# A change to a kernel

A Trainium2 kernel in raw Bass. Each change is traced through the code before it is run; then its result is given, and at the end why.

## The inputs

The reference program's inputs, by name, type and shape:

~~~text
L0_attn_x: float32 [4, 1024, 128]
L0_attn_Wq: float32 [128, 128]
L0_attn_Wk: float32 [128, 128]
L0_attn_Wv: float32 [128, 128]
L0_attn_Wo: float32 [128, 128]
L0_ffn_w_router: float32 [8, 128]
L0_ffn_w_gate: float32 [8, 352, 128]
L0_ffn_w_up: float32 [8, 352, 128]
L0_ffn_w_down: float32 [8, 128, 352]
~~~

## The kernel

This version passes the check below. Parts that the changes do not touch are left out, as marked.

~~~python
from contextlib import ExitStack
import numpy as np
import concourse.bass as bass
from concourse import mybir
ALU = mybir.AluOpType
ACT = mybir.ActivationFunctionType
AX = mybir.AxisListType
F32 = mybir.dt.float32
BF16 = mybir.dt.bfloat16
U32 = mybir.dt.uint32
I32 = mybir.dt.int32
P = 128
B, S, D = 4, 1024, 128
JT = S // P
HJ = JT // 2
NHB = 2 * B
NT = B * JT
H, DH = 16, 8
HG = 4
NG = B * H // HG
GB = H // HG
NPART = 3
SROWS = NPART * NPART * DH
VA = DH + 1
E, I = 8, 352
ST = 256
SJ = ST // P
TOP = 2
TB = 4
FT = 40
IC = [(0, 128), (128, 128), (256, I - 256)]
WCOL = 2 * I + 3 * P
EPS = 1e-6
LN_EPS = 1e-5
BIG = 3.0e38
QH = 512
QKCLIP = 5.0
SHIFT = (1.0 + 2.0 * (DH - 1) * QKCLIP * QKCLIP) / (2.0 * DH ** 0.5)
NIT = NG // 2
STEPS = 2 * 2 * JT
FFN0 = 2
FK = 8
NFFN = FT // FK
GU = 3 * FK
X_AT = (0, 3, 7, 11, 15, 18, 22, 26)
Y_AT = (5, 8, 12, 16, 20, 23, 27, 31)
GU_AT = {x + 1 + c: 3 * k + c for k, x in enumerate(X_AT) for c in range(3)}
class Stage:
    def __init__(self, lo, hi, qkv=(), wo=(), logits=(), ffn=False, late=None):
        self.lo, self.hi, self.ffn, self.carry, self.last = lo, hi, ffn, lo > 0, hi == NIT
        self.qkv, self.wo, self.late, self.logits = qkv, wo, late, logits
        uses = [(8 * n + 9, "o", n) for n in range(3)]
        if self.carry:
            uses += [(1, "o", 3)]
        uses += [(st + 1, "logits", 1 + i) for i, st in enumerate(logits)]
        for i, (offset, steps, parts) in enumerate(qkv):
            uses += [(steps[0], "vT", i)] + [(st, "qkv", (i, j)) for j, st in enumerate(steps[1:])]
            uses += [(st, "part", (i, t)) for t, st in enumerate(parts)]
        for i, (offset, at, proj) in enumerate(wo):
            uses += [(at, "aT", i), (proj, "proj", i)]
        if ffn:
            uses += [(st, "x", k) for k, st in enumerate(X_AT)] + [(st, "y", k) for k, st in enumerate(Y_AT)]
        uses.sort(key=lambda u: u[0])
        self.uses = [u[1:] for u in uses]
        self.at = {st: [i for i, u in enumerate(uses) if u[0] == st] for st in range(STEPS)}
        fills = sorted([(q[1][0] - 1, "vT", i, q[0]) for i, q in enumerate(qkv)]
                       + [(w[1] - 1, "aT", i, w[0]) for i, w in enumerate(wo)])
        self.nfill = len(fills)
        self.fill = {f[0]: f[1:] for f in fills}
        self.filling = {(kind, i): n for n, (_, kind, i, _) in enumerate(fills)}
    def use(self, kind, n=0):
        return self.uses.index((kind, n))
STAGES = [
    Stage(0, 1, logits=(6, 10, 12), late=20),
    Stage(1, 2, qkv=((1, (2, 3, 4, 5, 6), (12, 14, 15)), (2, (12, 13, 14, 16, 18), (24, 26, 27))), late=28),
    Stage(2, 6, qkv=((2, (2, 4, 6, 10, 13), (19, 21, 24)),), wo=((-2, 28, 30),), ffn=True, late=26),
    Stage(6, 7, wo=((-2, 28, 30),), ffn=True, late=24),
    Stage(7, 8, wo=((-2, 2, 4), (-1, 26, 27))),
]
SPLIT_ACT = {1: "squares", 3: "roots", 5: "first", 7: "second"}
SPLIT_DVE = {2: "sums", 4: "time", 6: "rest", 8: "last"}
HEAD_USES = [("vT", 0)] + [("qkv", j) for j in range(HJ)] + [("part", t) for t in range(NPART)]
RANK_AT = 19
HEAD_HB = 2
TAIL_USES = [("o", 3), ("aT", 0), ("proj", 0)]
K_SINH = 14
OUT_AT = (14, 19, 27)
EPI = ((0, 2 * JT), (2 * JT, 3 * JT), (3 * JT, 3 * JT + HJ), (3 * JT + HJ, NT))
def factorial(n):
    return 1.0 if n < 2 else n * factorial(n - 1)
def block_program(nc, x, wqkv, wo, wr, wpack, out):
    assert FT % FK == 0 and FT * ST >= TOP * B * S + E * (ST - 1) - ST + 1
    x_d = x.rearrange("b (p j) d -> b p j d", j=JT)
    out_d = out.rearrange("b (p j) d -> b p j d", j=JT)
    qk_d = nc.dram_tensor("qk_parts", (2, B, GB, NPART, DH * HG, S), BF16, kind="Internal").ap()
    v_d = nc.dram_tensor("v_aug", (B, GB, P, JT, HG * VA), F32, kind="Internal").ap()
    xs_d = nc.dram_tensor("expert_in", (FT * ST, D), F32, kind="Internal").ap()
    ys_d = nc.dram_tensor("expert_out", (FT * ST, D), F32, kind="Internal").ap()
    xs_rows = xs_d.rearrange("(f p j) d -> f p j d", p=P, j=SJ)
    ys_rows = ys_d.rearrange("(f p j) d -> f p j d", p=P, j=SJ)
    with ExitStack() as ctx:
        def sb(name, shape, dt=F32):
            return ctx.enter_context(nc.sbuf_tensor(name, shape, dt))
        def sem(name):
            return ctx.enter_context(nc.semaphore(name))
        ps = ctx.enter_context(nc.psum_tensor("ps", [P, 8, 512], F32))
        x_all = sb("x_all", [P, B, JT, D])
        xn_all = sb("xn_all", [P, B, JT, D])
        v_all = sb("v_all", [P, B, JT, D])
        attn = sb("attn", [P, NIT, 2, JT, HG * DH])
        wproj = sb("wproj", [P, NHB, HJ, D])
        osb = sb("osb", [P, QH])[:]
        th = sb("th", [P, 2, ST])[:]
        ga = sb("ga", [P, 2, ST])[:]
        rows4 = sb("rows4", [P, HJ, D])[:]
        rT = sb("rT", [P, QH])[:]
        xsT = sb("xsT", [P, ST])[:]
        stats = sb("stats", [P, JT, 6])
        mv = sb("mv", [P, NT, 2])
        ident = sb("ident", [P, P])
        identb = sb("identb", [P, P], BF16)
        tri = sb("tri", [P, P])
        ones = sb("ones", [P, P])
        wqkv_s = sb("wqkv_s", [P, 3 * D])
        wo_s = sb("wo_s", [P, D])
        wr_s = sb("wr_s", [P, E])
        col = {n: sb("c_" + n, [P, B, JT]) for n in (
            "sd", "rstd", "ss", "x0", "z", "zp", "m", "r", "a", "ln", "d", "d0", "dd", "q", "dn",
            "dne", "rec", "sc", "v0", "w1", "w2")}
        slot = [sb(f"slot{k}", [P, NT], U32) for k in range(TOP)]
        tile_expert = sb("tile_expert", [1, FT], I32)
        qk = sb("qk", [P, HJ, 2 * D])
        rest = sb("rest", [P, HJ, 2 * D])
        qss = sb("qss", [P, 2 * HJ * GB, HG])
        parts = sb("parts", [P, NPART, HJ, 2 * D], BF16)
        partT = sb("partT", [P, NPART, 2, HJ * P], BF16)
        vbuf = sb("vbuf", [P, GB, HJ, HG * VA])
        qst = [sb(f"qst{k}", [SROWS, HG, S], BF16) for k in range(2)]
        kst = [sb(f"kst{k}", [SROWS, HG, S], BF16) for k in range(2)]
        vst = [sb(f"vst{k}", [P, JT, HG * VA]) for k in range(2)]
        ex = sb("ex", [P, 2, HG, QH])
        orec = sb("orec", [P, HJ, HG])
        w_ex = [sb(f"w_ex{k}", [P, WCOL]) for k in range(TB)]
        xs_s = [sb(f"xs_s{k}", [P, SJ, D]) for k in range(TB)]
        ys_s = [sb(f"ys_s{k}", [P, SJ, D]) for k in range(TB)]
        hT = sb("hT", [P, 2, 3, ST])
        tiny = {n: sb("t_" + n, [P, NT]) for n in ("m1", "m2", "r1", "r2", "dm", "em", "s1")}
        iota_e = sb("iota_e", [P, E])
        iota_n = sb("iota_n", [P, B * S // ST])
        iota_t = sb("iota_t", [1, FT])
        cnt = {n: sb("n_" + n, [P, E]) for n in ("n", "tl", "ct", "off")}
        one8 = sb("one8", [P, E * NT])
        vsq = w_ex[0][:, 0:S].rearrange("p (j d) -> p j d", d=D)
        xnT, zeros = w_ex[1][:, 0:S], w_ex[2][:, 0:1024]
        rt = {n: wproj[:].rearrange("p a j d -> p (a j d)")[:, 256 * i:256 * (i + 1)] for i, n in enumerate(
            ("logit", "eq", "oh1", "l2", "oh2", "mask", "tot", "incl", "excl", "rk", "s1p", "cmp", "tail"))}
        te = lambda n: rt[n].rearrange("p (t e) -> p t e", e=E)
        et = lambda n: rt[n].rearrange("p (e t) -> p e t", e=E)
        ni = iota_n.shape[1]
        esq = rest[:].rearrange("p j n -> p (j n)").rearrange("p (t d) -> p t d", d=D)
        cmp16 = rt["cmp"][:, 0:E * ni].rearrange("p (e i) -> p e i", e=E)
        rest_r = wproj[:].rearrange("p a j d -> p (a j d)")[0:1, 3328:]
        cmpt = rest_r[:, 0:FT * E].rearrange("p (f e) -> p f e", e=E)
        tef = rest_r[:, FT * E:FT * E + FT]
        def bank(n, dt=F32):
            return ps[:, n, :] if dt == F32 else ps[:, n, :].bitcast(dt)
        O_BANK, GU_BANK, LENT = 4, 5, 7
        names = """consts x_loaded w_loaded zeros_set zero_filled vbuf_ones
            stats_ready mv_ready sd_ready rstd_ready xn_ready clipped vsq_ready ss_ready
            xnT_psum xnT_ready head_logits logits_read
            chain_dve chain_act router_dve mask_ready rank_psum exp_dm slots_ready experts_ready scattered
            rows_ready lent_written lent_read qksq_ready qkss_ready q0_ready comp0
            p0_ready rest_ready p1_ready p2_ready part_stored v_stored
            scores_ready exp_done pv_done o_free o_rec
            gu_psum tanh_done gate_done h_ready
            norm2_ready norm_ready epi_dve fss_ready x0_ready y_added out_ready out_stored""".split()
        s = {n: sem(n) for n in names}
        stack_loaded = [sem(f"stack_loaded{k}") for k in range(2)]
        tile_loaded = [sem(f"tile_loaded{k}") for k in range(TB)]
        y_stored = [sem(f"y_stored{k}") for k in range(TB)]
        y_back = [sem(f"y_back{b}") for b in range(B)]
        NSTACK = 1 + NPART + 1
        def affine(i, a, c):
            return i * a + c
        def lent_base(sg, it):
            before = HEAD_HB * len(HEAD_USES) + sum(len(t.uses) * (t.hi - t.lo) for t in STAGES if t.hi <= sg.lo)
            return lambda c: affine(it, len(sg.uses), before - sg.lo * len(sg.uses) + c)
        def rows_base(sg, it):
            before = HEAD_HB + sum(t.nfill * (t.hi - t.lo) for t in STAGES if t.hi <= sg.lo)
            return lambda c: affine(it, sg.nfill, before - sg.lo * sg.nfill + c)
        LENT_ALL = HEAD_HB * len(HEAD_USES) + sum(len(t.uses) * (t.hi - t.lo) for t in STAGES)
        ROWS_ALL = HEAD_HB + sum(t.nfill * (t.hi - t.lo) for t in STAGES)
        def run(eng, body):
            for sg in STAGES:
                if sg.hi - sg.lo == 1:
                    body(sg, sg.lo)
                else:
                    with eng.Fori(sg.lo, sg.hi) as it:
                        body(sg, it)
        block = ctx.enter_context(nc.Block())
        @block.sync
        def _(sp):
            for k in range(TB):
                sp.sem_inc(y_stored[k], 16)
            sp.dma_start(x_all[:, 0], x_d[0]).then_inc(s["x_loaded"], 16)
            sp.dma_start(wqkv_s[:], wqkv).then_inc(s["w_loaded"], 16)
            sp.dma_start(wr_s[:], wr).then_inc(s["w_loaded"], 16)
            sp.dma_start(wo_s[:], wo).then_inc(s["w_loaded"], 16)
            for b in range(1, B):
                sp.wait_ge(s["x_loaded"], 16 * b)
                sp.dma_start(x_all[:, b], x_d[b]).then_inc(s["x_loaded"], 16)
            def store_v(b, half):
                sp.dma_start(v_d.rearrange("b g p (a j) n -> b a p g (j n)", a=2)[b, half],
                             vbuf[:].rearrange("p g j n -> p g (j n)")).then_inc(s["v_stored"], 16)
            def store_part(b, half, t):
                dst = qk_d.rearrange("w b g t n (a s) -> w b t a g n s", a=2)
                for w in range(2):
                    sp.dma_start(dst[w, b, t, half], partT[:, t, w, :]).then_inc(s["part_stored"], 16)
            def load_stack(g, par):
                k_rows = qk_d.rearrange("w b g t n s -> w (b g) (t n) s").rearrange("w g (tc h) s -> w g tc (h s)", h=HG)
                q_rows = qk_d.rearrange("w b g t (c h) s -> w (b g) t c (h s)", h=HG)
                sp.dma_start(kst[par][:].rearrange("r h s -> r (h s)"),
                             k_rows[1, bass.ds(g, 1)].to_broadcast((NPART, NPART * DH, HG * S))
                             ).then_inc(stack_loaded[par], 16)
                for r in range(NPART):
                    rows = slice(NPART * DH * r, NPART * DH * (r + 1))
                    sp.dma_start(qst[par][rows].rearrange("r h s -> r (h s)"),
                                 q_rows[0, g, r:r + 1].to_broadcast((NPART, DH, HG * S))
                                 ).then_inc(stack_loaded[par], 16)
                sp.dma_start(vst[par][:].rearrange("p j n -> p (j n)"),
                             v_d.rearrange("b g p j n -> (b g) p (j n)")[g]).then_inc(stack_loaded[par], 16)
            def load_tile(f, k):
                e = sp.value_load(tile_expert[0:1, bass.ds(f, 1)], min_val=0, max_val=E - 1)
                sp.dma_start(w_ex[k][:], wpack[e]).then_inc(tile_loaded[k], 16)
                sp.dma_start(xs_s[k][:], xs_rows[f]).then_inc(tile_loaded[k], 16)
            for hb in range(HEAD_HB):
                use = lambda kind, n: hb * len(HEAD_USES) + HEAD_USES.index((kind, n)) + 1
                sp.wait_ge(s["lent_read"], use("qkv", HJ - 1))
                store_v(hb // 2, hb % 2)
                for t in range(NPART):
                    sp.wait_ge(s["lent_read"], use("part", t))
                    store_part(hb // 2, hb % 2, t)
            sp.wait_ge(s["part_stored"], 16 * 2 * NPART * HEAD_HB)
            sp.wait_ge(s["v_stored"], 16 * HEAD_HB)
            load_stack(0, 0)
            load_stack(1, 1)
            sp.wait_ge(s["zeros_set"], 1)
            flat = xs_d.rearrange("(p r) d -> p (r d)", p=P)
            for i in range(flat.shape[1] // 1024):
                sp.dma_start(flat[:, 1024 * i:1024 * (i + 1)], zeros).then_inc(s["zero_filled"], 16)
            def iteration(sg, it):
                lent = lent_base(sg, it)
                for st in range(STEPS):
                    if st == 1 and sg.carry:
                        sp.wait_ge(s["pv_done"], it * 4)
                        load_stack(it * 2 + 1, 1)
                    if sg.ffn and st in Y_AT:
                        k = Y_AT.index(st)
                        sp.wait_ge(s["lent_read"], lent(sg.use("y", k) + 1))
                        f = affine(it, FK, k - FFN0 * FK)
                        sp.dma_start(ys_rows[f], ys_s[k % TB][:]).then_inc(y_stored[k % TB], 16)
                        if sg.hi < FFN0 + NFFN or k < FK - TB:
                            load_tile(affine(it, FK, k - FFN0 * FK + TB), k % TB)
                    for i, (offset, steps, parts_at) in enumerate(sg.qkv):
                        hb = it + offset
                        if st == steps[-1]:
                            sp.wait_ge(s["lent_read"], lent(sg.use("qkv", (i, HJ - 1)) + 1))
                            store_v(hb // 2, hb % 2)
                        if st in parts_at:
                            t = parts_at.index(st)
                            sp.wait_ge(s["lent_read"], lent(sg.use("part", (i, t)) + 1))
                            store_part(hb // 2, hb % 2, t)
                    if st == sg.late:
                        sp.wait_ge(s["pv_done"], it * 4 + 2)
                        if sg.qkv:
                            sp.wait_ge(s["part_stored"], affine(it, 32 * NPART, 3 * 32 * NPART))
                            sp.wait_ge(s["v_stored"], affine(it, 16, 3 * 16))
                        load_stack(it * 2 + 2, 0)
                if sg.hi == FFN0:
                    sp.wait_ge(s["experts_ready"], 1)
                    sp.wait_ge(s["scattered"], 16 * TOP * NT)
                    for k in range(TB):
                        load_tile(k, k)
            run(sp, iteration)
            for b in range(B):
                sp.wait_ge(s["out_ready"], b + 1)
                sp.dma_start(out_d[b], x_all[:, b]).then_inc(s["out_stored"], 16)
            sp.wait_ge(s["out_stored"], 16 * B)
        @block.gpsimd
        def _(pool):
            g = nc.gpsimd
            c = s["consts"]
            g.memset(ident[:], 0.0).then_inc(c, 1)
            g.memset(identb[:], 0.0).then_inc(c, 1)
            g.memset(tri[:], 1.0).then_inc(c, 1)
            g.memset(ones[:], 1.0).then_inc(c, 1)
            g.memset(one8[:], 1.0).then_inc(c, 1)
            pool.wait_ge(c, 5)
            eye = dict(compare_op=ALU.not_equal, fill=1.0, base=0, pattern=[[-1, P]], channel_multiplier=1)
            g.affine_select(out=ident[:], in_=ident[:], **eye).then_inc(c, 1)
            g.affine_select(out=identb[:], in_=identb[:], **eye).then_inc(c, 1)
            g.affine_select(out=tri[:], in_=tri[:], compare_op=ALU.is_gt, fill=0.0, base=0, pattern=[[1, P]],
                            channel_multiplier=-1).then_inc(c, 1)
            g.iota(iota_e[:], [[-1, E]], base=E, channel_multiplier=0,
                   allow_small_or_imprecise_dtypes=True).then_inc(c, 1)
            g.iota(iota_n[:], [[ST, iota_n.shape[1]]], base=0, channel_multiplier=0,
                   allow_small_or_imprecise_dtypes=True).then_inc(c, 1)
            g.iota(iota_t[:], [[1, FT]], base=0, channel_multiplier=0,
                   allow_small_or_imprecise_dtypes=True).then_inc(c, 1)
            g.memset(vbuf[:], 1.0).then_inc(s["vbuf_ones"], 1)
            g.memset(zeros, 0.0).then_inc(s["zeros_set"], 1)
            for b in range(1, B):
                pool.wait_ge(s["clipped"], b + 1)
                pool.wait_ge(s["ss_ready"], b)
                v = v_all[:, b, :, 1:]
                g.tensor_tensor(vsq[:, :, 1:], v, v, ALU.mult).then_inc(s["vsq_ready"], 1)
            pool.wait_ge(s["slots_ready"], TOP)
            pool.wait_ge(s["zero_filled"], 16 * (FT * ST * D // P // 1024))
            rows = xn_all[:].rearrange("p b j d -> p (b j) d")
            for t in range(NT):
                for k in range(TOP):
                    g.indirect_dma_start(xs_d, bass.IndirectOffsetOnAxis(ap=slot[k][:, t:t + 1], axis=0),
                                         rows[:, t, :], None).then_inc(s["scattered"], 16)
            for k in range(TB):
                pool.wait_ge(y_stored[k], 16 + 16 * FT // TB)
            pool.wait_ge(s["scattered"], 16 * TOP * NT)
            for t in range(NT):
                for k, dst in ((0, xn_all), (1, v_all)):
                    g.indirect_dma_start(dst[:].rearrange("p b j d -> p (b j) d")[:, t, :], None, ys_d,
                                         bass.IndirectOffsetOnAxis(ap=slot[k][:, t:t + 1], axis=0)
                                         ).then_inc(y_back[t // JT], 16)
        @block.scalar
        def _(act):
            A = nc.scalar.activation
            def number(n, t0, t1):
                return col[n][:].rearrange("p b j -> p (b j)")[:, t0:t1]
            def deviation(t0, t1):
                act.wait_ge(s["mv_ready"], t1 // JT)
                A(number("sd", t0, t1), mv[:, t0:t1, 1], ACT.Sqrt, bias=LN_EPS).then_inc(s["sd_ready"], 1)
            def log_map(part, group, t0, t1):
                if part == "x0":
                    act.wait_ge(s["ss_ready"], t1 // JT)
                    A(number("x0", t0, t1), number("ss", t0, t1), ACT.Sqrt, bias=1.0 + EPS).then_inc(s["chain_act"], 1)
                elif part == "roots":
                    act.wait_ge(s["chain_dve"], 13 * group + 3)
                    A(number("r", t0, t1), number("m", t0, t1), ACT.Sqrt).then_inc(s["chain_act"], 1)
                    act.wait_ge(s["chain_dve"], 13 * group + 7)
                    A(number("dn", t0, t1), number("q", t0, t1), ACT.Sqrt).then_inc(s["chain_act"], 1)
                else:
                    act.wait_ge(s["chain_dve"], 13 * group + 8)
                    A(number("ln", t0, t1), number("a", t0, t1), ACT.Ln).then_inc(s["chain_act"], 1)
            deviation(0, JT)
            act.wait_ge(s["clipped"], 1)
            A(vsq[:, :, 1:], v_all[:, 0, :, 1:], ACT.Square).then_inc(s["vsq_ready"], 1)
            for part in ("x0", "roots", "log"):
                log_map(part, 0, 0, JT)
            def split(part, hb):
                if part == "squares":
                    A(rest[:], qk[:], ACT.Square).then_inc(s["qksq_ready"], 1)
                elif part == "roots":
                    act.wait_ge(s["qkss_ready"], hb + 1)
                    A(qss[:], qss[:], ACT.Sqrt, bias=1.0 + EPS).then_inc(s["q0_ready"], 1)
                elif part == "first":
                    act.wait_ge(s["comp0"], affine(hb, 2, 2))
                    A(parts[:, 0], qk[:], ACT.Copy).then_inc(s["p0_ready"], 1)
                else:
                    act.wait_ge(s["rest_ready"], hb + 1)
                    A(parts[:, 1], rest[:], ACT.Copy).then_inc(s["p1_ready"], 1)
            for hb in range(HEAD_HB):
                act.wait_ge(s["lent_read"], hb * len(HEAD_USES) + HEAD_USES.index(("qkv", HJ - 1)) + 1)
                for part in ("squares", "roots", "first", "second"):
                    split(part, hb)
            def iteration(sg, it):
                for st in range(STEPS):
                    for hp in range(2):
                        act.wait_ge(s["scores_ready"], affine(it, 2 * STEPS, 2 * st + hp + 1))
                        A(ex[:, st % 2, 2 * hp:2 * hp + 2, :], ps[:, 2 * hp:2 * hp + 2, :], ACT.Exp,
                          scale=DH ** -0.5, bias=SHIFT).then_inc(s["exp_done"], 1)
                        if hp == 0 and sg.ffn and st - 1 in GU_AT:
                            n = GU_AT[st - 1]
                            m = IC[n % 3][1]
                            act.wait_ge(s["gu_psum"], affine(it, GU, n + 1 - FFN0 * GU))
                            A(th[0:m, n % 2, :], bank(GU_BANK + n % 2)[0:m, 0:ST], ACT.Tanh,
                              scale=0.5).then_inc(s["tanh_done"], 1)
                    for i, (offset, steps, _) in enumerate(sg.qkv):
                        if st == steps[-1] + 1:
                            act.wait_ge(s["lent_read"], lent_base(sg, it)(sg.use("qkv", (i, HJ - 1)) + 1))
                        if st - steps[-1] in SPLIT_ACT:
                            split(SPLIT_ACT[st - steps[-1]], it + offset)
                    if sg.lo == 0:
                        if st == 3:
                            deviation(JT, NT)
                        if st in (12, 14, 16):
                            log_map({12: "x0", 14: "roots", 16: "log"}[st], 1, JT, NT)
                        if st == 19:
                            act.wait_ge(s["mask_ready"], 2)
                            A(tiny["em"][:], tiny["dm"][:], ACT.Exp).then_inc(s["exp_dm"], 1)
                    if sg.lo == NIT - 2:
                        if st == 8:
                            norms(0)
                        if st == 19:
                            time_parts(0)
                    if sg.last:
                        if st in (6, 29):
                            norms({6: 1, 29: 2}[st])
                        if st == 12:
                            time_parts(1)
            def norms(group):
                act.wait_ge(s["norm2_ready"], group + 1)
                A(number("sd", *EPI[group]), number("q", *EPI[group]), ACT.Sqrt).then_inc(s["norm_ready"], 1)
            def time_parts(group):
                act.wait_ge(s["fss_ready"], group + 1)
                A(number("x0", *EPI[group]), number("ss", *EPI[group]), ACT.Sqrt, bias=1.0 + EPS
                  ).then_inc(s["x0_ready"], 1)
            run(act, iteration)
            time_parts(2)
            norms(3)
            time_parts(3)
        @block.vector
        def _(dve):
            V = nc.vector
            tiles = lambda v: v.rearrange("p b j d -> p (b j) d")
            number = lambda n: col[n][:].rearrange("p b j -> p (b j)")
            def token_stats(b):
                dve.wait_ge(s["x_loaded"], 16 * (b + 1))
                if b:
                    dve.wait_ge(s["mv_ready"], b)
                for j in range(JT):
                    ins = V.bn_stats(stats[:, j], x_all[:, b, j])
                ins.then_inc(s["stats_ready"], 1)
                dve.wait_ge(s["stats_ready"], b + 1)
                for j in range(JT):
                    ins = V.bn_aggr(mv[:, b * JT + j], stats[:, j])
                ins.then_inc(s["mv_ready"], 1)
            def inverse_deviation(group, t0, t1):
                dve.wait_ge(s["sd_ready"], group + 1)
                V.reciprocal(number("rstd")[:, t0:t1], number("sd")[:, t0:t1]).then_inc(s["rstd_ready"], 1)
                dve.wait_ge(s["rstd_ready"], group + 1)
            def normalise(b):
                for t in range(b * JT, (b + 1) * JT):
                    ins = V.tensor_scalar(tiles(xn_all[:])[:, t], tiles(x_all[:])[:, t], mv[:, t, 0:1],
                                          number("rstd")[:, t:t + 1], ALU.subtract, ALU.mult)
                ins.then_inc(s["xn_ready"], 1)
                dve.wait_ge(s["xn_ready"], b + 1)
                V.tensor_scalar(v_all[:, b], xn_all[:, b], 8.0, -8.0, ALU.min, ALU.max).then_inc(s["clipped"], 1)
            def turn_xn(b):
                if b:
                    dve.wait_ge(s["logits_read"], b)
                for half in range(2):
                    dve.wait_ge(s["xnT_psum"], 2 * b + half + 1)
                    V.tensor_copy(xnT[:, half * QH:(half + 1) * QH], bank(GU_BANK + half)).then_inc(s["xnT_ready"], 1)
            def keep_logits(b, src):
                return V.tensor_copy(rt["logit"][:, b * JT * E:(b + 1) * JT * E], src[:, 0:JT * E]
                                     ).then_inc(s["logits_read"], 1)
            def sum_v(b):
                dve.wait_ge(s["vsq_ready"], b + 1)
                V.tensor_reduce(col["ss"][:, b], vsq[:, :, 1:], AX.X, ALU.add).then_inc(s["ss_ready"], 1)
            done = [0]
            def link(ins):
                done[0] += 1
                ins.then_inc(s["chain_dve"], 1)
                dve.wait_ge(s["chain_dve"], done[0])
            def log_map(part, group, t0, t1):
                C = {n: number(n)[:, t0:t1] for n in col}
                if part == "first":
                    dve.wait_ge(s["chain_act"], 4 * group + 1)
                    link(V.tensor_scalar(C["z"], C["x0"], 1.0 + EPS, None, ALU.max))
                    link(V.tensor_scalar(C["zp"], C["z"], 1.0, None, ALU.add))
                    link(V.scalar_tensor_tensor(out=C["m"], in0=C["z"], scalar=-1.0, in1=C["zp"], op0=ALU.add,
                                                op1=ALU.mult))
                    link(V.tensor_tensor(C["d0"], C["x0"], C["z"], ALU.subtract))
                    link(V.tensor_tensor(C["dd"], C["d0"], C["d0"], ALU.mult))
                    link(V.tensor_tensor(C["dne"], C["ss"], C["dd"], ALU.subtract))
                    link(V.tensor_scalar(C["q"], C["dne"], EPS, None, ALU.max))
                elif part == "second":
                    dve.wait_ge(s["chain_act"], 4 * group + 2)
                    link(V.tensor_tensor(C["a"], C["z"], C["r"], ALU.add))
                    dve.wait_ge(s["chain_act"], 4 * group + 3)
                    link(V.tensor_scalar(C["dne"], C["dn"], EPS, None, ALU.add))
                    link(V.reciprocal(C["rec"], C["dne"]))
                else:
                    dve.wait_ge(s["chain_act"], 4 * group + 4)
                    link(V.tensor_scalar(C["d"], C["ln"], 1e-3, None, ALU.max))
                    link(V.tensor_tensor(C["sc"], C["d"], C["rec"], ALU.mult))
                    link(V.tensor_tensor(C["v0"], C["sc"], C["d0"], ALU.mult))
            token_stats(0)
            inverse_deviation(0, 0, JT)
            normalise(0)
            turn_xn(0)
            sum_v(0)
            for part in ("first", "second", "third"):
                log_map(part, 0, 0, JT)
            dve.wait_ge(s["head_logits"], 1)
            keep_logits(0, bank(0))
            def fill_v(hb):
                t = bass.ds(hb * HJ, HJ)
                V.tensor_tensor(rows4[:, :, 1:], tiles(v_all[:])[:, t, 1:],
                                number("sc")[:, t].unsqueeze(2).to_broadcast((P, HJ, D - 1)), ALU.mult)
                V.tensor_copy(rows4[:, :, 0], number("v0")[:, t]).then_inc(s["rows_ready"], 1)
            def read_qkv(src, j):
                V.tensor_scalar(qk[:, j, :], src[:, 0:2 * D], QKCLIP, -QKCLIP, ALU.min, ALU.max)
                V.tensor_copy(vbuf[:, :, j, :].rearrange("p g (h c) -> p g h c", h=HG)[:, :, :, 0:DH],
                              src[:, 2 * D:3 * D].rearrange("p (g h c) -> p g h c", g=GB, h=HG)
                              ).then_inc(s["lent_read"], 1)
            wgc = qk[:].rearrange("p j (w g c h) -> p j w g c h", w=2, g=GB, c=DH)
            sums = rest[:].rearrange("p j n -> p (j n)").rearrange("p (n c h) -> p n h c", c=DH, h=HG)[:, :, :, 1:]
            tq = qss[:].rearrange("p (j w g) h -> p j w g h", j=HJ, w=2)
            def split(part, hb):
                if part == "sums":
                    dve.wait_ge(s["qksq_ready"], hb + 1)
                    V.tensor_reduce(qss[:], sums, AX.X, ALU.add).then_inc(s["qkss_ready"], 1)
# ... lines 512 to 521 left out
            def part_copy(src, t):
                V.tensor_copy(partT[:, t].rearrange("p w s -> p (w s)"), src).then_inc(s["lent_read"], 1)
            dve.wait_ge(s["vbuf_ones"], 1)
            for hb in range(HEAD_HB):
                u0 = hb * len(HEAD_USES)
                fill_v(hb)
                for i, (kind, n) in enumerate(HEAD_USES):
                    if (kind, n) == ("part", 0):
                        for part in ("sums", "time", "rest", "last"):
# ... lines 531 to 546 left out
            def R(ins):
                steps[0] += 1
                ins.then_inc(s["router_dve"], 1)
                dve.wait_ge(s["router_dve"], steps[0])
# ... lines 551 to 553 left out
            T = {n: t[:] for n, t in tiny.items()}
            N = {n: t[:] for n, t in cnt.items()}
            def best_expert(best, oh, key, src):
                R(V.tensor_reduce(T[best], te(src), AX.X, ALU.max))
                R(V.tensor_tensor(te("eq"), te(src), by_e(T[best]), ALU.is_equal))
                R(V.tensor_tensor(te("eq"), te("eq"), iota_te, ALU.mult))
                R(V.tensor_reduce(T[key], te("eq"), AX.X, ALU.max))
                R(V.tensor_tensor(te(oh), iota_te, by_e(T[key]), ALU.is_equal))
            def choose_first():
                dve.wait_ge(s["logits_read"], B)
                dve.wait_ge(s["consts"], 11)
                best_expert("m1", "oh1", "r1", "logit")
            def choose_second():
                R(V.scalar_tensor_tensor(out=rt["l2"], in0=rt["oh1"], scalar=-BIG, in1=rt["logit"], op0=ALU.mult,
                                         op1=ALU.add))
                best_expert("m2", "oh2", "r2", "l2")
            def choices():
                V.tensor_tensor(et("mask").rearrange("p e t -> p t e"), te("oh1"), te("oh2"), ALU.add
                                ).then_inc(s["mask_ready"], 1)
                V.tensor_tensor(T["dm"], T["m2"], T["m1"], ALU.subtract).then_inc(s["mask_ready"], 1)
            def counts():
                dve.wait_ge(s["rank_psum"], 1)
                R(V.tensor_copy(rt["tot"], bank(GU_BANK)[:, 0:E * NT]))
                R(V.tensor_tensor_scan(rt["incl"], one8[:], rt["tot"], 0.0, ALU.mult, ALU.add))
                R(V.tensor_tensor(rt["excl"], rt["incl"], rt["tot"], ALU.subtract))
            def expert_offsets():
                R(V.tensor_tensor(N["n"], et("incl")[:, :, NT - 1], et("excl")[:, :, 0], ALU.subtract))
                R(V.tensor_tensor(cmp16, N["n"].unsqueeze(2).to_broadcast((P, E, ni)),
                                  iota_n[:].unsqueeze(1).to_broadcast((P, E, ni)), ALU.is_gt))
                R(V.tensor_reduce(N["tl"], cmp16, AX.X, ALU.add))
                R(V.tensor_tensor_scan(N["ct"], one8[:, 0:E], N["tl"], 0.0, ALU.mult, ALU.add))
                R(V.tensor_tensor(N["off"], N["ct"], N["tl"], ALU.subtract))
                R(V.scalar_tensor_tensor(out=N["off"], in0=N["off"], scalar=float(ST), in1=et("excl")[:, :, 0],
                                         op0=ALU.mult, op1=ALU.subtract))
            def ranks():
                R(V.tensor_tensor(et("excl"), et("excl"), by_t(N["off"]), ALU.add))
                R(V.tensor_tensor(rt["rk"], rt["excl"], bank(GU_BANK)[:, E * NT:2 * E * NT], ALU.add))
            def slots(k, oh):
                R(V.tensor_tensor(te("s1p"), te(oh), et("rk").rearrange("p e t -> p t e"), ALU.mult))
                R(V.tensor_reduce(T["s1"], te("s1p"), AX.X, ALU.add))
                V.tensor_copy(slot[k][:], T["s1"]).then_inc(s["slots_ready"], 1)
                dve.wait_ge(s["slots_ready"], k + 1)
            def tile_experts():
                R(V.tensor_tensor(cmpt, iota_t[:].unsqueeze(2).to_broadcast((1, FT, E)),
                                  N["ct"][0:1].unsqueeze(1).to_broadcast((1, FT, E)), ALU.is_ge))
                R(V.tensor_reduce(tef, cmpt, AX.X, ALU.add))
                V.tensor_scalar(tile_expert[:], tef, float(E - 1), None, ALU.min).then_inc(s["experts_ready"], 1)
            def expert_weights():
                dve.wait_ge(s["exp_dm"], 1)
                R(V.tensor_scalar(T["s1"], T["em"], 1.0, None, ALU.add))
                R(V.reciprocal(number("w1"), T["s1"]))
                R(V.tensor_tensor(number("w2"), T["em"], number("w1"), ALU.mult))
# ... lines 606 to 638 left out
            def L(ins):
                links[0] += 1
                ins.then_inc(s["epi_dve"], 1)
                dve.wait_ge(s["epi_dve"], links[0])
            def sum_squares(t0, t1):
                L(V.tensor_tensor(esq[:, 0:t1 - t0, 1:], wp[:, t0:t1, 1:], wp[:, t0:t1, 1:], ALU.mult))
                L(V.tensor_reduce(number("ss")[:, t0:t1], esq[:, 0:t1 - t0, 1:], AX.X, ALU.add))
            def norm_squares(group):
                t0, t1 = EPI[group]
                V.tensor_scalar(number("q")[:, t0:t1], number("ss")[:, t0:t1], 0.0, EPS, ALU.max, ALU.add
                                ).then_inc(s["norm2_ready"], 1)
            def sinh_factor(group):
                t0, t1 = EPI[group]
                F = {n: number(n)[:, t0:t1] for n in col}
# ... lines 653 to 663 left out
            def scale_clip(t0, t1):
                w = wp[:, t0:t1]
                L(V.tensor_tensor(w, w, number("sc")[:, t0:t1].unsqueeze(2).to_broadcast((P, t1 - t0, D)), ALU.mult))
                L(V.tensor_scalar(w, w, 8.0, -8.0, ALU.min, ALU.max))
                sum_squares(t0, t1)
            def set_time(group):
                t0, t1 = EPI[group]
                dve.wait_ge(s["x0_ready"], group + 1)
                L(V.tensor_copy(wp[:, t0:t1, 0], number("x0")[:, t0:t1]))
            def add_attention(t0, t1):
                L(V.tensor_tensor(xt[:, t0:t1], xt[:, t0:t1], wp[:, t0:t1], ALU.add))
            def add_experts(b):
                dve.wait_ge(y_back[b], 16 * TOP * JT)
                for k, (y, w) in enumerate(((y1, "w1"), (y2, "w2"))):
                    for t in range(b * JT, (b + 1) * JT):
                        ins = V.scalar_tensor_tensor(out=xt[:, t], in0=y[:, t], scalar=number(w)[:, t:t + 1],
                                                     in1=xt[:, t], op0=ALU.mult, op1=ALU.add)
                    ins.then_inc(s["y_added"], 1)
                    dve.wait_ge(s["y_added"], b * TOP + k + 1)
# ... lines 683 to 727 left out
            def copy_sums(it, n):
                dve.wait_ge(s["pv_done"], affine(it, 4, n + 1))
                V.tensor_copy(osb, bank(O_BANK)).then_inc(s["o_free"], 1)
            def read_sums(it, n):
                o = bank(LENT).rearrange("p (t h r) -> p t h r", t=HJ, h=HG)
                V.reciprocal(orec[:], o[:, :, :, DH]).then_inc(s["o_rec"], 1)
                dve.wait_ge(s["o_rec"], affine(it, 4, n + 1))
                t0 = n % 2 * HJ
                V.tensor_tensor(attn[:, it, n // 2, t0:t0 + HJ, :].rearrange("p t (h c) -> p t h c", h=HG),
                                o[:, :, :, 0:DH], orec[:].unsqueeze(3).to_broadcast((P, HJ, HG, DH)),
                                ALU.mult).then_inc(s["lent_read"], 1)
            def fill_a(hb):
                heads = attn[:].rearrange("p (b a) c (f j) d -> p b a c f j d", a=2, f=2)
                for a in range(2):
                    ins = V.tensor_copy(rows4.rearrange("p j (a c d) -> p a c j d", a=2, c=2)[:, a],
                                        heads[:, hb // 2, a, :, hb % 2])
                ins.then_inc(s["rows_ready"], 1)
# ... lines 745 to 831 left out
        def _(pe):
            M = nc.tensor.matmul
            def transposes(dst, src, n):
                for j in range(n):
                    last = nc.tensor.transpose(dst[:, j * P:(j + 1) * P], src[:, j, :], ident[:])
                return last
            pe.wait_ge(s["consts"], 11)
            pe.wait_ge(s["w_loaded"], 48)
            def turn_xn(b):
                pe.wait_ge(s["xn_ready"], b + 1)
                if b:
                    pe.wait_ge(s["xnT_ready"], 2 * b)
                for half in range(2):
                    transposes(bank(GU_BANK + half), xn_all[:, b, half * HJ:], HJ).then_inc(s["xnT_psum"], 1)
            def logits(b, dst):
                pe.wait_ge(s["xnT_ready"], 2 * b + 2)
                for j in range(JT):
                    last = M(dst[:, j * E:(j + 1) * E], xnT[:, j * P:(j + 1) * P], wr_s[:], start=True, stop=True)
                return last
            turn_xn(0)
            logits(0, bank(0)).then_inc(s["head_logits"], 1)
            def qkv(dst, j):
                return M(dst[:, 0:3 * D], rT[:, j * P:(j + 1) * P], wqkv_s[:], start=True, stop=True)
            def part_transposes(dst, t, hb):
                pe.wait_ge(s[f"p{t}_ready"], hb + 1)
                for w in range(2):
                    for j in range(HJ):
                        last = nc.tensor.transpose(dst[:, (w * HJ + j) * P:(w * HJ + j + 1) * P],
                                                   parts[:, t, j, w * D:(w + 1) * D], identb[:])
                return last
            for hb in range(HEAD_HB):
                for i, (kind, n) in enumerate(HEAD_USES):
                    u = hb * len(HEAD_USES) + i
                    free, rows_turned = u - 3, u - i + 1
# ... lines 866 to 877 left out
            def rank():
                pe.wait_ge(s["mask_ready"], 1)
                M(bank(GU_BANK)[:, 0:E * NT], ones[:], rt["mask"], start=True, stop=True)
                M(bank(GU_BANK)[:, E * NT:2 * E * NT], tri[:], rt["mask"], start=True, stop=True
                  ).then_inc(s["rank_psum"], 1)
            def weigh(it, st):
                par, kb = st // (2 * JT), st % JT
                if kb == 0:
                    pe.wait_ge(s["o_free"], affine(it, 4, st // JT + 1))
                for h in range(HG):
                    last = M(bank(O_BANK)[32 * h:32 * h + VA, :], vst[par][:, kb, h * VA:(h + 1) * VA],
                             ex[:, st % 2, h, :], start=(kb == 0), stop=(kb == JT - 1))
                if kb == JT - 1:
                    last.then_inc(s["pv_done"], 1)
            def iteration(sg, it):
                lent, rows = lent_base(sg, it), rows_base(sg, it)
                def scores(st):
                    par, qh, kb = st // (2 * JT), st // JT % 2, st % JT
                    if st % (2 * JT) == 0:
                        pe.wait_ge(stack_loaded[par], affine(it, 16 * NSTACK, 16 * NSTACK))
                    for hp in range(2):
                        if st or sg.carry:
                            pe.wait_ge(s["exp_done"], affine(it, 2 * STEPS, 2 * st + hp - 1))
                        for h in (2 * hp, 2 * hp + 1):
                            last = M(ps[:, h, :], kst[par][:, h, kb * P:(kb + 1) * P],
                                     qst[par][:, h, qh * QH:(qh + 1) * QH], start=True, stop=True)
                        last.then_inc(s["scores_ready"], 1)
                def lent_bank(use):
# ... lines 906 to 911 left out
                    elif kind == "y":
                        pe.wait_ge(s["h_ready"], affine(it, GU, 3 * n + 3 - FFN0 * GU))
                        for j in range(SJ):
                            for c, (i0, m) in enumerate(IC):
                                last = M(bank(LENT)[:, j * P:(j + 1) * P], hT[0:m, n % 2, c, j * P:(j + 1) * P],
                                         w_ex[n % TB][0:m, 2 * I + c * P:2 * I + (c + 1) * P], start=(c == 0),
# ... lines 918 to 933 left out
                def gate_up(n):
                    k, c = n // 3, n % 3
                    i0, m = IC[c]
                    if c == 0:
                        pe.wait_ge(s["lent_read"], lent(sg.use("x", k) + 1))
                    if n > 1:
                        pe.wait_ge(s["h_ready"], affine(it, GU, n - 1 - FFN0 * GU))
                    for u in range(2):
                        last = M(bank(GU_BANK + n % 2)[0:m, u * ST:(u + 1) * ST],
                                 w_ex[k % TB][:, u * I + i0:u * I + i0 + m], xsT, start=True, stop=True)
                    last.then_inc(s["gu_psum"], 1)
# ... lines 945 to 958 left out
            def project():
                for j in range(HJ):
                    last = M(bank(LENT)[:, j * P:(j + 1) * P], rT[:, j * P:(j + 1) * P], wo_s[:], start=True, stop=True)
                return last
# ... lines 963 to 973 left out
def kernel(L0_attn_x, L0_attn_Wq, L0_attn_Wk, L0_attn_Wv, L0_attn_Wo, L0_ffn_w_router, L0_ffn_w_gate, L0_ffn_w_up,
# ... lines 975 to 979 left out
    x, wq, wk, wv, wo, wr, wg, wu, wd = a
    gch = lambda w: w.reshape(GB, HG, DH, D).transpose(0, 2, 1, 3).reshape(D, D).T
    wqkv = np.concatenate([gch(wq), gch(wk), wv.T], axis=1)
    down = np.zeros((E, 3 * P, D), wd.dtype)
# ... lines 984 to 989 left out
    aps = [nc.dram_tensor(k, v.shape, mybir.dt.from_np(v.dtype), kind="ExternalInput").ap() for k, v in arrays.items()]
    out = nc.dram_tensor("out", (B, S, D), F32, kind="ExternalOutput").ap()
# ... lines 992 to 995 left out
~~~

## The check

Each version is built for the chip and then run in the instruction-level simulator with its race detector on. The run must end, and the outputs must be finite and agree with the reference within bounds. A version can fail by a data race, a semaphore race, a deadlock, NaN or inf, wrong values, a read of memory that it has not written, or a refusal by the build. The simulator fills memory that was never written with NaN and refuses most reads of bytes that still belong to an earlier tile.

## Change 1, to the kernel above

~~~diff
--- before.py
+++ after.py
@@ -21,6 +21,7 @@
 GB = H // HG
 NPART = 3
 SROWS = NPART * NPART * DH
+KROWS = 96
 VA = DH + 1
 E, I = 8, 352
 ST = 256
@@ -135,8 +136,8 @@
         parts = sb("parts", [P, NPART, HJ, 2 * D], BF16)
         partT = sb("partT", [P, NPART, 2, HJ * P], BF16)
         vbuf = sb("vbuf", [P, GB, HJ, HG * VA])
-        qst = [sb(f"qst{k}", [SROWS, HG, S], BF16) for k in range(2)]
-        kst = [sb(f"kst{k}", [SROWS, HG, S], BF16) for k in range(2)]
+        qst = [sb(f"qst{k}", [KROWS, HG, S], BF16) for k in range(2)]
+        kst = [sb(f"kst{k}", [KROWS, HG, S], BF16) for k in range(2)]
         vst = [sb(f"vst{k}", [P, JT, HG * VA]) for k in range(2)]
         ex = sb("ex", [P, 2, HG, QH])
         orec = sb("orec", [P, HJ, HG])
@@ -165,7 +166,7 @@
         def bank(n, dt=F32):
             return ps[:, n, :] if dt == F32 else ps[:, n, :].bitcast(dt)
         O_BANK, GU_BANK, LENT = 4, 5, 7
-        names = """consts x_loaded w_loaded zeros_set zero_filled vbuf_ones
+        names = """consts x_loaded w_loaded zeros_set zero_filled vbuf_ones stacks_zero
             stats_ready mv_ready sd_ready rstd_ready xn_ready clipped vsq_ready ss_ready
             xnT_psum xnT_ready head_logits logits_read
             chain_dve chain_act router_dve mask_ready rank_psum exp_dm slots_ready experts_ready scattered
@@ -219,7 +220,7 @@
             def load_stack(g, par):
                 k_rows = qk_d.rearrange("w b g t n s -> w (b g) (t n) s").rearrange("w g (tc h) s -> w g tc (h s)", h=HG)
                 q_rows = qk_d.rearrange("w b g t (c h) s -> w (b g) t c (h s)", h=HG)
-                sp.dma_start(kst[par][:].rearrange("r h s -> r (h s)"),
+                sp.dma_start(kst[par][0:SROWS].rearrange("r h s -> r (h s)"),
                              k_rows[1, bass.ds(g, 1)].to_broadcast((NPART, NPART * DH, HG * S))
                              ).then_inc(stack_loaded[par], 16)
                 for r in range(NPART):
@@ -242,6 +243,7 @@
                     store_part(hb // 2, hb % 2, t)
             sp.wait_ge(s["part_stored"], 16 * 2 * NPART * HEAD_HB)
             sp.wait_ge(s["v_stored"], 16 * HEAD_HB)
+            sp.wait_ge(s["stacks_zero"], 4)
             load_stack(0, 0)
             load_stack(1, 1)
             sp.wait_ge(s["zeros_set"], 1)
@@ -308,6 +310,10 @@
             g.iota(iota_t[:], [[1, FT]], base=0, channel_multiplier=0,
                    allow_small_or_imprecise_dtypes=True).then_inc(c, 1)
             g.memset(vbuf[:], 1.0).then_inc(s["vbuf_ones"], 1)
+            pool.wait_ge(s["vbuf_ones"], 1)
+            for i, stack in enumerate((kst[0], qst[0], kst[1], qst[1])):
+                g.memset(stack[64:KROWS], 0.0).then_inc(s["stacks_zero"], 1)
+                pool.wait_ge(s["stacks_zero"], i + 1)
             g.memset(zeros, 0.0).then_inc(s["zeros_set"], 1)
             for b in range(1, B):
                 pool.wait_ge(s["clipped"], b + 1)
~~~

### Trace

**Step 1. The hunks.**
- `KROWS = 96` is a new constant beside `SROWS` = 3·3·8 = 72.
- `qst0/1` and `kst0/1` go from [72, 4, 1024] bf16 to [96, 4, 1024] bf16.
- `names` gains the semaphore `stacks_zero`.
- `load_stack`: the k destination becomes `kst[par][0:SROWS]`.
- The SP head gains `sp.wait_ge(s["stacks_zero"], 4)` before `load_stack(0, 0)`.
- Pool: after the `vbuf` memset it waits `vbuf_ones` at 1, then runs four memsets of rows 64..95, each adding 1 to `stacks_zero` and followed by a wait for i + 1. The `zeros` memset comes after them.

**Step 2. Space.** Each stack holds 4·1024·2 = 8192 bytes per partition before and after. Only the partition count grows, and an SBUF tensor reserves its bytes on all 128 partitions whatever its first dimension. Growth per partition is zero.
Semaphores: `names` holds about sixty, plus 2 + 4 + 4 + 4 = 14 in lists. One more stays far below the 256 that the Trainium skill's overview gives per core.

**Step 3. Who reads the new rows?** `scores` takes `kst[par][:, h, kb * P:(kb + 1) * P]` and `qst[par][:, h, qh * QH:(qh + 1) * QH]`. The `[:]` now spans 96 partitions in both operands, so the contraction is K = 96 with 128 output rows and 512 columns. Both operands start at partition 0 with equal counts; 96 is within the 128-row array and the output is still one bank of 512 fp32. The destination `ps[:, h, :]` is unchanged, with `start=True, stop=True`. The operands are legal.

**Step 4. Are rows 72..95 written in all four tensors before a read?** The loop runs over `(kst[0], qst[0], kst[1], qst[1])`, with `stack[64:KROWS]`:
- i = 0: kst0 rows 64..95, all HG and S, value 0.0, semaphore to 1.
- i = 1: qst0, to 2.
- i = 2: kst1, to 3.
- i = 3: qst1, to 4.

Rows 72..95 are covered in every one. Rows 64..71 are zeroed too and must be overwritten by the loads. The k load writes 0..71. The q loads for r = 0, 1, 2 write 0..23, 24..47 and 48..71. Together they cover all rows up to 71, so no unwritten row is left among the 96. Each padded product is 0·0, and the score is the old 72-term sum plus zeros.

**Step 5. Can a memset land on top of loaded data in rows 64..71?** The loads are issued by SP after `sp.wait_ge(s["stacks_zero"], 4)`. Only the four memsets increment that semaphore, each by 1, so 4 means all four have completed. A Pool completion is raised once the writes have landed, as the Trainium skill's "GPSIMD Engine Reference" states. `load_stack(0, 0)` and `load_stack(1, 1)` both follow the wait in SP's program. The write-after-write pair is ordered for both parities.

**Step 6. Is PE ordered after the memset of 72..95, which no DMA rewrites?** PE waits `stack_loaded[par]` at `affine(it, 16 * NSTACK, 16 * NSTACK)`. NSTACK = 1 + 3 + 1 = 5, so iteration 0 waits for 80. Each `load_stack` issues one k, three q and one v transfer, 5·16 = 80. Those increments come from DMAs issued after the SP wait for 4. The chain is memset, `stacks_zero`, SP wait, DMA issue, completion, PE wait. It holds for par 0 at st = 0 and for par 1 at st = 16. The counts of `stack_loaded` are unchanged.

**Step 7. Later trips.** In iteration 3, at st = 1, SP waits `pv_done` ≥ 12 and loads par 1; at `sg.late` it waits 14 and loads par 0. Each load writes only rows 0..71. PE's reads of 72..95 meet no later writer. The last pair, iteration 7, takes par 1 at st = 1 after 28, and par 0 was loaded in iteration 6 by `load_stack(14, 0)`. Rows 72..95 stay zero throughout. The old-reader guard through `pv_done` covers the same matmuls as before, since each group of sums follows the scores feeding it.

**Step 8. Shapes of the load.** `kst[par][0:SROWS].rearrange("r h s -> r (h s)")` is [72, 4096], exactly the destination used when the tensor itself had 72 rows. The source is 3 copies of 24 rows of 4096. Without the slice it would have been 96 rows against 72; `[0:SROWS]` closes that. The `qst` destinations already slice by `rows`.

**Step 9. The memset operand.** Start partition is 64, 32 partitions, 4·1024 contiguous bf16 elements each, in SBUF, on GpSimd. It starts on a quadrant boundary and touches no PSUM. Its neighbours write `vbuf` and `zeros` (w_ex[2]), disjoint from the stacks, and waits stand between them. The Q7 core split raises no read hazard, since a memset reads nothing.

**Step 10. Could the added waits make a cycle?** Pool's waits there are `vbuf_ones` ≥ 1, met by its own memset just before, and 1, 2, 3, 4 on its own increments. None depends on another engine. SP reaches its wait after `lent_read`, `part_stored` and `v_stored`. DVE needs `vbuf_ones` for the head, raised before the new block. Its log map for batch 0 takes `vsq` from ScalarE, so the delayed Pool loop (b from 1) does not feed the head. No cycle appears.

**Step 11. The delayed `zeros` memset.** SP waits `zeros_set` ≥ 1 before the fills, and Pool waits `zero_filled` before scattering. `w_ex[2]` is reloaded by `load_tile` only after `scattered`. The delay leaves that order intact.

**Step 12. Semaphore race on `stacks_zero`.** It has one incrementing engine, whose increments are separated by waits, and no clear. The value 4 is its final value, so the SP wait has one meaning.

**Step 13. Unseen lines.** Parts of the DVE and PE programs are left out; whether one borrows `kst` or `qst` as scratch is not visible. The printed aliases use `w_ex`, `wproj` and `rest` only.

**Step 14. Weighing.** No fault was found. The riskiest new access is PE's read of rows 72..95, written only by Pool; the line `sp.wait_ge(s["stacks_zero"], 4)` ahead of the loads closes it through `stack_loaded`. The forecast is that the version will pass.

Verdict before the run: it passes the check (chance of passing: 94 in 100).

### Result

The version passed the check.

## Why change 1 passed

A near version failed with a data race:

~~~text
RaceCondition: Serialization hazard (Pool instruction with Q7 core 4 writing SBUF partitions 64-79 then Pool instruction with Q7 core 0 writing SBUF partitions 64-79): the earlier instruction is Pool instruction #17 and engine Pool is only synchronized with Pool instructions through #9 when the current instruction issues; two Q7 cores both reading, or both writing, the same 16 SBUF partitions at the same time can corrupt data and hang the Pool engine (seen on trn2 hardware). Make the Pool engine wait for the earlier instruction's completion before it issues the current one.
Earlier instruction:
[cut]
~~~

From that version to this one:

~~~diff
--- before.py
+++ after.py
@@ -311,6 +311,8 @@
                    allow_small_or_imprecise_dtypes=True).then_inc(c, 1)
             g.memset(vbuf[:], 1.0).then_inc(s["vbuf_ones"], 1)
-            for stack in (kst[0], qst[0], kst[1], qst[1]):
+            pool.wait_ge(s["vbuf_ones"], 1)
+            for i, stack in enumerate((kst[0], qst[0], kst[1], qst[1])):
                 g.memset(stack[64:KROWS], 0.0).then_inc(s["stacks_zero"], 1)
+                pool.wait_ge(s["stacks_zero"], i + 1)
             g.memset(zeros, 0.0).then_inc(s["zeros_set"], 1)
             for b in range(1, B):
~~~

The version holds because Pool waits after each instruction whose partitions the next one takes up with another core mapping. The new `g.memset(stack[64:KROWS], 0.0)` starts at partition 64. Cores are counted from the operand's start, so its core 0 writes partitions 64-79. `g.memset(vbuf[:], 1.0)` just before it starts at partition 0, so there core 4 writes partitions 64-79.

The buffers share no byte. The rule, which the message states, concerns two Q7 cores both writing the same 16 partitions at once.

The near version lacked `pool.wait_ge(s["vbuf_ones"], 1)` and the waits for `i + 1`. Its message gives core 4 then core 0, with Pool synchronized only through #9 while the earlier instruction is #17. The pair is likely the `vbuf` memset and the `kst[0]` memset, since its text is cut.

The added `vbuf_ones` wait closes that pair. The last loop wait, `stacks_zero` at 4, closes the reverse change of mapping before `g.memset(zeros, 0.0)`, which starts at partition 0 again. The loads stay behind `sp.wait_ge(s["stacks_zero"], 4)`, and they rewrite rows 0 to 71 only, so rows 72 to 95 stay zero.

On a chip. No chip run of this version is shown, and a pass in the simulator leaves that open.

The trace in hindsight. The forecast was right. Step 9 came nearest to the deciding point with "waits stand between them", but it argued from disjoint buffers and from "a memset reads nothing". The message's hazard also covers two cores both writing, with no shared byte, and the step did not work out core 0 against core 4 on partitions 64-79. Step 10 listed the waits at 1 and at 1 to 4 only to rule out a cycle. Step 14 ranked PE's read of rows 72..95 first, while the near version broke on the Pool memsets. Recounted: 5·16 = 80, 58 names plus 14 in lists, 3·24 = 72 rows. Step 13 names unseen lines as a doubt; the pass settles it for the simulator.

To carry over. When a Pool compute instruction starting at a nonzero partition is added, map its Q7 cores from that start and compare them with its Pool neighbours on the same partitions. Where the core differs, look for a wait on the earlier one's completion, even if the buffers are disjoint.
